# A change to a kernel

A Trainium2 kernel in raw Bass. Each change is traced through the code before it is run; then its result is given, and at the end why.

## The inputs

From the reference program:

~~~python
kernel_name = 'mk_vit_tower_d1_tok_img1024_r4_8304e5'
~~~

The reference program's inputs, by name, type and shape:

~~~text
x: float32 [32, 3, 128, 128]
L0_tok_W: float32 [768, 256]
L0_attn_W_qkv: float32 [256, 3072]
L0_attn_W_out: float32 [1024, 256]
L0_ffn_ln1_g: float32 [256]
L0_ffn_ln1_b: float32 [256]
L0_ffn_ln2_g: float32 [256]
L0_ffn_ln2_b: float32 [256]
L0_ffn_wq: float32 [256, 256]
L0_ffn_bq: float32 [256]
L0_ffn_wk: float32 [256, 256]
L0_ffn_bk: float32 [256]
L0_ffn_wv: float32 [256, 256]
L0_ffn_bv: float32 [256]
L0_ffn_wo: float32 [256, 256]
L0_ffn_bo: float32 [256]
L0_ffn_gate_w: float32 [256, 8]
L0_ffn_gate_b: float32 [8]
L0_ffn_w1: float32 [8, 256, 1024]
L0_ffn_b1: float32 [8, 1024]
L0_ffn_w2: float32 [8, 1024, 256]
L0_ffn_b2: float32 [8, 256]
~~~

## The kernel

This version passes the check below. Parts that the changes do not touch are left out, as marked.

~~~python
from contextlib import ExitStack
import concourse.bass as bass
from concourse import mybir
from concourse.alu_op_type import AluOpType as ALU
F32 = mybir.dt.float32
I32 = mybir.dt.int32
U32 = mybir.dt.uint32
ACT = mybir.ActivationFunctionType
AX_X = mybir.AxisListType.X
P = 128
IMAGES, CHANNELS, IMG, PATCH = 32, 3, 128, 16
GRID = IMG // PATCH
TOKENS = GRID * GRID
HID = 256
KH = HID // P
FEATURES = CHANNELS * PATCH * PATCH
FT = FEATURES // P
GROUP = 4
GROUPS = IMAGES // GROUP
GT = GROUP * TOKENS
FOLD = FEATURES // TOKENS
BANDS = GROUP * CHANNELS * GRID
FEATURE_LOADS = 16 * 2 * GROUP * CHANNELS
TILES = IMAGES * TOKENS // P
HEADS, D1, D2 = 16, 64, 16
PAIRS = HEADS // 2
HD = HEADS * D1
KO = HD // P
EXPERTS, FFN = 8, 1024
KF = FFN // P
SLOT_TILES = TILES + EXPERTS - 1
EPS = 1e-5
KEPT = 2 * HID + 1
NOBODY = 2 * IMAGES * TOKENS
COLUMNS = {"ln1_g": 0, "ln1_b": 2, "ln2_g": 4, "ln2_b": 6, "bq": 8, "bk": 10, "bv": 12, "b1": 14}
ROWS = 14 + EXPERTS * KF
class Part:
    PHASES = {"start": "n", "first": "cn", "body": "cfn", "final": "cf", "last": "f"}
    def __init__(self, kind, i=None):
        self.kind = kind
        self.i = i
        phases = self.PHASES[kind]
        at = {"start": -1, "first": 0, "body": None if i is None else i + 1, "final": GROUPS - 1, "last": GROUPS}[kind]
        self.c = at if "c" in phases else None
        self.f = at - 1 if "f" in phases else None
        self.n = at + 1 if "n" in phases else None
class Ring:
    def __init__(self, nc, ctx, name, uses):
        self.banks = [ctx.enter_context(nc.psum_tensor(f"{name}{b}", [P, 512], F32)) for b in range(2)]
        self.full = [ctx.enter_context(nc.semaphore(f"{name}{b}_full")) for b in range(2)]
        self.emptied = [ctx.enter_context(nc.semaphore(f"{name}{b}_emptied")) for b in range(2)]
        self.uses = {kind: [u for u in uses if u[1] in phases] for kind, phases in Part.PHASES.items()}
        assert all(len(u) % 2 == 0 for u in self.uses.values())
    def _where(self, kind, step):
        return [u[0] for u in self.uses[kind]].index(step)
    def _count(self, kind, b, n=None):
        mine = self.uses[kind][:n][b::2] if n is not None else self.uses[kind][b::2]
        return len(mine), sum(u[2] for u in mine)
    def _before(self, part, b, which):
        start, first, body, final = (self._count(kind, b)[which] for kind in ("start", "first", "body", "final"))
        return {
            "start": 0,
            "first": start,
            "body": start + first + (0 if part.i is None else part.i) * body,
            "final": start + first + (GROUPS - 2) * body,
            "last": start + first + (GROUPS - 2) * body + final,
        }[part.kind]
    def _at(self, part, step, which, inclusive):
        n = self._where(part.kind, step)
        return self._before(part, n % 2, which) + self._count(part.kind, n % 2, n + inclusive)[which]
    def bank(self, part, step):
        return self.banks[self._where(part.kind, step) % 2]
    def wait_empty(self, engine, part, step):
        value = self._at(part, step, 1, 0)
        if not (isinstance(value, int) and value == 0):
            engine.wait_ge(self.emptied[self._where(part.kind, step) % 2], value)
    def wait_full(self, engine, part, step):
        engine.wait_ge(self.full[self._where(part.kind, step) % 2], self._at(part, step, 0, 1))
    def wait_read(self, engine, part, step):
        engine.wait_ge(self.emptied[self._where(part.kind, step) % 2], self._at(part, step, 1, 1))
    def wait_read_in_previous(self, engine, part, step):
        tails = set()
        for kind in {"body": ("first", "body"), "final": ("body",), "last": ("final",)}[part.kind]:
            n = self._where(kind, step)
            tails.add((n % 2, self._count(kind, n % 2)[1] - self._count(kind, n % 2, n + 1)[1]))
        (b, tail), = tails
        engine.wait_ge(self.emptied[b], self._before(part, b, 1) - tail)
    def full_of(self, part, step):
        return self.full[self._where(part.kind, step) % 2]
    def emptied_of(self, part, step):
        return self.emptied[self._where(part.kind, step) % 2]
def vit_tower(nc, x, tok_w, qkv_w, out_w, ln1_g, ln1_b, ln2_g, ln2_b, wq, bq, wk, bk, wv, bv, wo, bo,
              gate_w, gate_b, w1, b1, w2, b2, out):
    ctx = ExitStack()
    with ctx:
        def sb(name, shape, dt=F32, where=ctx):
            return where.enter_context(nc.sbuf_tensor(name, shape, dt))
        def sem(name):
            return ctx.enter_context(nc.semaphore(name))
        slot_rows = nc.dram_tensor("slot_rows", [SLOT_TILES * P, KEPT], F32, kind="Internal").ap()
        kept_all = sb("kept_all", [P, TILES, KEPT])
        logits_all = sb("logits_all", [P, TILES, EXPERTS])
        bo_row = sb("bo_row", [P, HID])
        gate_b_row = sb("gate_b_row", [P, EXPERTS])
        columns = sb("columns", [P, ROWS])
        identity = sb("identity", [P, P])
        earlier = sb("earlier", [P, P])
# ... lines 108 to 118 left out
        def column(name, k, rows=slice(0, P)):
            return columns[rows, COLUMNS[name] + k:COLUMNS[name] + k + 1]
# ... lines 121 to 137 left out
        probsT = sb("probsT", [P, HEADS, P], where=tower)
        h1 = sb("h1", [P, 2, HID], where=tower)
        z = sb("z", [P, 2, HID], where=tower)
        zT = sb("zT", [P, KH, GT], where=tower)
# ... lines 142 to 157 left out
        hnT = sb("hnT", [P, KH, GT], where=tower)
# ... lines 159 to 196 left out
        r_shift = sb("r_shift", [P, EXPERTS], where=experts)
        r_slot = sb("r_slot", [P, TILES], where=experts)
        r_ended = sb("r_ended", [P, SLOT_TILES, EXPERTS - 1], where=experts)
        r_expert = sb("r_expert", [P, SLOT_TILES], where=experts)
        experts.close()
        turn = Ring(nc, ctx, "turn", [
            ("zT0", "c", 1), ("zT1", "c", 1), ("hnT", "f", 1), ("fpT00", "f", 2), ("fpT01", "f", 2),
            ("fpT10", "f", 2), ("fpT11", "f", 2), ("pT00", "c", 2), ("pT01", "c", 2), ("pT10", "c", 2),
            ("pT11", "c", 2), ("z2T", "f", 1)])
        proj = Ring(nc, ctx, "proj", [
            ("qk0", "c", 1), ("qk1", "c", 1), ("qk2", "c", 1), ("qk3", "c", 1), ("fqk0", "f", 1), ("fqk1", "f", 1),
            ("fv0", "f", 1), ("fv1", "f", 1), ("qk4", "c", 1), ("qk5", "c", 1), ("qk6", "c", 1), ("qk7", "c", 1), ("v00", "c", 1),
            ("v01", "c", 1), ("v10", "c", 1), ("v11", "c", 1), ("wo0", "f", 1), ("wo1", "f", 1), ("out0", "c", 1),
            ("gate0", "f", 1), ("gate1", "f", 1), ("tok0", "n", 1), ("tok1", "n", 1), ("out1", "c", 1)])
        score = Ring(nc, ctx, "score", [("fs0", "f", 1), ("fs1", "f", 1), ("fs2", "f", 1), ("fs3", "f", 1),
                                        ("s0", "c", 1), ("s1", "c", 1), ("s2", "c", 1), ("s3", "c", 1)])
        mix = Ring(nc, ctx, "mix", [("fo0", "f", 1), ("fo1", "f", 1), ("o00", "c", 1), ("o01", "c", 1),
                                    ("o10", "c", 1), ("o11", "c", 1)])
        consts_made = sem("consts_made")
        vectors_landed = sem("vectors_landed")
        columns_ready = sem("columns_ready")
        columns_turned = sem("columns_turned")
        rows_landed = sem("rows_landed")
        tok_w_landed = sem("tok_w_landed")
# ... lines 221 to 232 left out
        norm = {n: {s: sem(f"norm_{n}_{s}") for s in ("stats", "moments", "var_eps", "rstd", "out")}
                for n in ("a", "u", "1", "2")}
# ... lines 235 to 266 left out
        def patches_of(n, half):
            at = n * PATCH * PATCH + 1 - half
            return (features[half * TOKENS:(half + 1) * TOKENS, at:at + PATCH * PATCH],
                    patch_rows[n * GRID:(n + 1) * GRID].rearrange("p j r w -> p j (r w)"))
        def of_image(tile, b):
            return tile[:, b // 2, :, b % 2]
        def per_group(per, group, done):
            return group * per + done
        def features_of(group):
            return per_group(FEATURE_LOADS, group, FEATURE_LOADS - FEATURE_LOADS // GROUP)
        block = ctx.enter_context(nc.Block())
        @block.sync
        def _(sync):
            def load_images(g):
                src = x[bass.ds(g * GROUP, GROUP)].rearrange("b c (i r) w -> (b c i) r w", i=GRID)
                sync.dma_start(image_rows[:], src).then_inc(image_landed, 16)
            def load_features(g, channels):
                sync.wait_ge(patch_rows_ready, g + 1)
                for n in channels:
                    for half in range(2):
                        sync.dma_start(*patches_of(n, half)).then_inc(features_landed, 16)
            load_images(0)
            sync.dma_start(tok_w_sb[:], tok_w.rearrange("(t p) h -> p t h", p=P)).then_inc(tok_w_landed, 16)
            for k in range(KH):
                sync.dma_start(qkv_raw[:, k, :], qkv_w[k * P:(k + 1) * P, :]).then_inc(qkv_landed, 16)
            load_features(0, range((GROUP - 1) * CHANNELS))
            sync.dma_start(out_w_sb[:], out_w.rearrange("(c p) h -> p c h", p=P)).then_inc(out_w_landed, 16)
            def next_group(g):
                sync.wait_ge(image_used, g)
                load_images(g)
                load_features(g, range(GROUP * CHANNELS))
            next_group(1)
            sync.wait_ge(empty_row_made, 2)
            sync.dma_start(slot_rows.rearrange("(s p) h -> p s h", p=P),
                           empty_row[:].unsqueeze(1).broadcast_to([P, SLOT_TILES, KEPT])).then_inc(slots_cleared, 16)
            with sync.Fori(2, GROUPS) as g:
                next_group(g)
            def load_expert(e):
                sync.dma_start(expert_w1[:, e], w1[e].rearrange("(k p) f -> p k f", p=P))\
                    .then_inc(expert_landed[e], 16)
                sync.dma_start(expert_w2[:, e], w2[e].rearrange("(c p) h -> p c h", p=P))\
                    .then_inc(expert_landed[e], 16)
            proj.wait_read(sync, Part("final"), "out1")
            for e in range(EXPERTS - 2):
                load_expert(e)
            score.wait_full(sync, Part("last"), "fs3")
            load_expert(EXPERTS - 2)
            for j in range(2):
                proj.wait_read(sync, Part("last"), f"gate{j}")
            sync.wait_ge(normed_kept, TILES)
            def load_slot_tile(s, buffer):
                sync.dma_start(slot_in[:, buffer], slot_rows[bass.ds(s * P, P), :]).then_inc(slot_in_landed[buffer], 16)
            def next_slot_tile(s, buffer):
                sync.wait_ge(slot_inT_full, s + 1)
                sync.wait_ge(slot_based, s + 1)
                load_slot_tile(s + 2, buffer)
            sync.wait_ge(scattered, 16 * TILES)
            load_slot_tile(0, 0)
            sync.dma_start(b2_rows[:], b2.rearrange("e h -> (e h)").partition_broadcast(P)).then_inc(b2_landed, 16)
            load_slot_tile(1, 1)
            load_expert(EXPERTS - 1)
# ... lines 328 to 370 left out
            def root(n, group):
                _, moments, var_eps, rstd = small[n]
                pool.wait_ge(norm[n]["moments"], per_group(2, group, 2))
                pool.tensor_tensor(var_eps[:], moments[:, :, 1], eps[:], ALU.add).then_inc(norm[n]["var_eps"], 1)
                pool.wait_ge(norm[n]["var_eps"], per_group(1, group, 1))
                pool.tensor_tensor(rstd[:], var_eps[:], minus_half[:], ALU.pow).then_inc(norm[n]["rstd"], 1)
            def scale_probs(n, tile, b, group):
                pool.wait_ge(softmax[n]["rsum"], per_group(GROUP, group, b + 1))
                rows = of_image(tile, b)
                pool.tensor_tensor(rows, rows, soft[n][2][:, b].unsqueeze(2).broadcast_to([P, PAIRS, TOKENS]),
                                   ALU.mult).then_inc(softmax[n]["probs"], 1)
            def bo_to_u(part):
                pool.wait_ge(norm["u"]["out"], per_group(2, part.f, 2))
                for j in range(2):
                    pool.tensor_tensor(u_bo[:, j], u[:, j], bo_row[:], ALU.add).then_inc(u_bo_ready, 1)
# ... lines 386 to 397 left out
            def keep_residual(part):
                for j in range(2):
                    proj.wait_read(pool, part, f"wo{j}")
                    pool.tensor_tensor(kept_all[:, bass.ds(part.f * 2 + j, 1), HID:2 * HID], h2[:, j:j + 1], x2[:, j:j + 1],
                                       ALU.add)\
                        .then_inc(residual_kept, 1)
            def keep_normed(part):
                for j in range(2):
                    pool.wait_ge(norm["2"]["out"], per_group(2, part.f, j + 1))
                    pool.tensor_copy(kept_all[:, bass.ds(part.f * 2 + j, 1), 0:HID], z2[:, j:j + 1]).then_inc(normed_kept, 1)
            def work(part):
                c, f, n = part.c, part.f, part.n
                if f is not None:
                    root("u", f)
                    root("1", f)
                    queries_by_head(part, (0, 1, 2))
                    scale_probs("f", fprobs, 0, f)
                    queries_by_head(part, (3,))
                    scale_probs("f", fprobs, 1, f)
                    bo_to_u(part)
                    scale_probs("f", fprobs, 2, f)
                    scale_probs("f", fprobs, 3, f)
                if c is not None:
                    for b in range(GROUP):
                        scale_probs("c", probs, b, c)
                if f is not None:
                    root("2", f)
                    keep_residual(part)
                    keep_normed(part)
                if n is not None:
                    root("a", n)
# ... lines 429 to 457 left out
            def base(s, buffer, pair):
                e = pool.value_load(expert_of[0:1, bass.ds(s, 1)], min_val=0, max_val=EXPERTS - 1)
                pool.wait_ge(slot_in_landed[buffer], (pair + 1) * 16)
                pool.tensor_tensor(slot_base[:, buffer], slot_in[:, buffer, HID:2 * HID], b2_rows[:, bass.ds(e * HID, HID)],
                                   ALU.add)
                pool.tensor_copy(slot_token[:, buffer:buffer + 1], slot_in[:, buffer, 2 * HID:]).then_inc(slot_based, 1)
            def store(s, buffer):
                pool.wait_ge(slot_based, s + 1)
                pool.wait_ge(slot_out_ready, s + 1)
                pool.tensor_tensor(wait_carrier_pool[:, buffer:buffer + 1], eps[:, 0:1], eps[:, 0:1], ALU.add)
                pool.indirect_dma_start(out=out_rows,
                                        out_offset=bass.IndirectOffsetOnAxis(ap=slot_token[:, buffer:buffer + 1], axis=0),
                                        in_=slot_out[:], in_offset=None, bounds_check=IMAGES * TOKENS - 1,
                                        oob_is_err=False).then_inc(slot_out_stored, 16)
# ... lines 472 to 477 left out
            def slot_tile(s, buffer, pair):
                pool.wait_ge(slot_out_stored, 16 * s)
                pool.tensor_tensor(wait_carrier_pool[:, 2 + buffer:3 + buffer], eps[:, 0:1], eps[:, 0:1], ALU.add)
                base(s + 1, 1 - buffer, pair + 1)
                store(s, buffer)
# ... lines 483 to 489 left out
        def _(dve):
            def stats(n, tile, j):
                dve.bn_stats(small[n][0][:, j], tile[:, j]).then_inc(norm[n]["stats"], 1)
            def moments(n, group):
                dve.wait_ge(norm[n]["stats"], per_group(2, group, 2))
                dve.memset(wait_carrier[:], 0.0)
                for j in range(2):
                    dve.bn_aggr(small[n][1][:, j], small[n][0][:, j]).then_inc(norm[n]["moments"], 1)
            def normed(n, dst, src, group):
                dve.wait_ge(norm[n]["rstd"], per_group(1, group, 1))
                for j in range(2):
                    dve.tensor_scalar(dst[:, j], src[:, j], small[n][1][:, j, 0:1], small[n][3][:, j:j + 1],
                                      ALU.subtract, ALU.mult).then_inc(norm[n]["out"], 1)
            def minus_max(n, tile, b, part, step, group):
                score.wait_full(dve, part, step)
                scores = score.bank(part, step)[:].rearrange("p (h t) -> p h t", h=PAIRS)
                dve.tensor_reduce(soft[n][0][:, b], scores, AX_X, ALU.max).then_inc(softmax[n]["max"], 1)
                dve.wait_ge(softmax[n]["max"], per_group(GROUP, group, b + 1))
                dve.tensor_tensor(of_image(tile, b), scores,
                                  soft[n][0][:, b].unsqueeze(2).broadcast_to([P, PAIRS, TOKENS]), ALU.subtract)\
                    .then_inc(score.emptied_of(part, step), 1)
            def row_sums(n, tile, b, group):
                dve.wait_ge(softmax[n]["exp"], per_group(GROUP, group, b + 1))
                dve.tensor_reduce(soft[n][1][:, b], of_image(tile, b), AX_X, ALU.add)\
                    .then_inc(softmax[n]["sum"], 1)
                dve.wait_ge(softmax[n]["sum"], per_group(GROUP, group, b + 1))
                dve.reciprocal(soft[n][2][:, b], soft[n][1][:, b]).then_inc(softmax[n]["rsum"], 1)
            def from_ring(ring, part, step, dst, src):
                ring.wait_full(dve, part, step)
                dve.tensor_copy(dst, src(ring.bank(part, step))).then_inc(ring.emptied_of(part, step), 1)
            def odd_image_blocks(part, steps, dst):
                for g, step in enumerate(steps):
                    turn.wait_full(dve, part, step)
                    src = turn.bank(part, step)[TOKENS:P].rearrange("p (h t) -> p h t", h=8)
                    dve.tensor_copy(dst[TOKENS:P, 8 * g:8 * g + 8, TOKENS:P], src)\
                        .then_inc(turn.emptied_of(part, step), 1)
            def by_patch(g):
                dve.wait_ge(image_landed, 16 * (g + 1))
                dve.tensor_copy(patch_rows[:], image_rows[:].rearrange("p r (j w) -> p j r w", j=GRID))\
                    .then_inc(patch_rows_ready, 1)
            def qk_out(part, m):
                step = f"qk{m}"
                proj.wait_full(dve, part, step)
                bank = proj.bank(part, step)
                dve.tensor_copy(qkT[:, m].rearrange("p s t -> p (s t)"), bank[:]).then_inc(proj.emptied_of(part, step), 1)
            def h2_out(part, j):
                proj.wait_full(dve, part, f"out{j}")
                dve.wait_ge(h1_moved, per_group(1, part.c, 1))
                dve.tensor_tensor(h2[:, j], proj.bank(part, f"out{j}")[:, 0:HID], h2[:, j], ALU.add)\
                    .then_inc(proj.emptied_of(part, f"out{j}"), 1)
            def work(part):
                c, f, n = part.c, part.f, part.n
                if f is not None:
                    proj.wait_read_in_previous(dve, part, "out1")
                    for j in range(2):
                        stats("u", h2, j)
                    moments("u", f)
                    normed("u", u, h2, f)
                    dve.wait_ge(norm["u"]["out"], per_group(2, f, 2))
                    for j in range(2):
                        stats("1", u, j)
# ... lines 551 to 559 left out
                if f is not None:
# ... lines 561 to 563 left out
                    dve.tensor_scalar(fkT[:, 1], bank[:, GT:2 * GT], column("bk", 1), None, ALU.add)\
                        .then_inc(proj.emptied_of(part, "fqk1"), 1)
                    minus_max("f", fprobs, 0, part, "fs0", f)
                if c is not None:
# ... lines 568 to 599 left out
                if f is not None:
                    mix.wait_full(dve, part, "fo1")
                    for k in range(KH):
                        ins = dve.tensor_scalar(foT[:, 1, k], mix.bank(part, "fo1")[:, k * P:(k + 1) * P], column("bv", k),
                                                None, ALU.add)
                    ins.then_inc(mix.emptied_of(part, "fo1"), 1)
                if c is not None:
                    row_sums("c", probs, 3, c)
                    odd_image_blocks(part, ("pT00", "pT01"), probsT)
                if f is not None:
                    for j in range(2):
                        dve.wait_ge(u_bo_ready, per_group(2, f, j + 1))
                        proj.wait_full(dve, part, f"wo{j}")
                        dve.tensor_tensor(x2[:, j], proj.bank(part, f"wo{j}")[:, 0:HID], u_bo[:, j], ALU.add)\
                            .then_inc(proj.emptied_of(part, f"wo{j}"), 1)
                    for j in range(2):
                        proj.wait_read(dve, part, f"wo{j}")
                        stats("2", x2, j)
                    moments("2", f)
                if c is not None:
                    from_ring(mix, part, "o01", oT[:, 0, KO // 2:], lambda bank: bank[:].rearrange("p (a t) -> p a t", t=P))
                    odd_image_blocks(part, ("pT10", "pT11"), probsT)
                if f is not None:
                    normed("2", z2, x2, f)
                if c is not None:
                    from_ring(mix, part, "o11", oT[:, 1, KO // 2:], lambda bank: bank[:].rearrange("p (a t) -> p a t", t=P))
                    h2_out(part, 0)
                if f is not None:
                    for j in range(2):
                        proj.wait_full(dve, part, f"gate{j}")
                        dve.tensor_tensor(logits_all[:, bass.ds(f * 2 + j, 1)],
                                          proj.bank(part, f"gate{j}")[:, 0:EXPERTS].unsqueeze(1),
                                          gate_b_row[:].unsqueeze(1), ALU.add)\
                            .then_inc(proj.emptied_of(part, f"gate{j}"), 1)
                if n is not None:
                    if c is not None:
                        dve.wait_ge(h1_moved, per_group(1, c, 1))
                    from_ring(proj, part, "tok1", h1[:, 1], lambda bank: bank[:, 0:HID])
                    for j in range(2):
                        proj.wait_read(dve, part, f"tok{j}")
                        stats("a", h1, j)
                    moments("a", n)
                    normed("a", z, h1, n)
                if c is not None:
                    h2_out(part, 1)
            by_patch(0)
            dve.wait_ge(qkv_landed, 32)
            by_kind = qkv_raw[:].rearrange("p k (m c s) -> p k s m c", m=PAIRS, s=3)
            for s in range(2):
                dve.tensor_copy(qk_w[:, 0, :, s], by_kind[:, 0, s])
            dve.tensor_copy(v_w[:, 0].rearrange("p (m c) -> p m c", m=PAIRS), by_kind[:, 0, 2]).then_inc(qkv_sorted, 1)
            work(Part("start"))
# ... lines 652 to 662 left out
            def then(ins):
                steps[0] += 1
                ins.then_inc(route, 1)
                dve.wait_ge(route, steps[0])
            last = Part("last")
            for j in range(2):
                proj.wait_read(dve, last, f"gate{j}")
            dve.wait_ge(normed_kept, TILES)
            by_tile = [P, TILES, EXPERTS]
            ranks_of = iota_expert[:].unsqueeze(1).broadcast_to(by_tile)
            then(dve.tensor_reduce(r_max[:], logits_all[:], AX_X, ALU.max))
            then(dve.tensor_tensor(r_cand[:], logits_all[:], r_max[:].unsqueeze(2).broadcast_to(by_tile), ALU.is_lt))
            then(dve.scalar_tensor_tensor(r_cand[:], r_cand[:], float(EXPERTS), ranks_of, ALU.mult, ALU.add))
# ... lines 676 to 704 left out
            def expert(s):
                return dve.value_load(expert_of[0:1, bass.ds(s, 1)], min_val=0, max_val=EXPERTS - 1)
            def rows_in(s):
                turn_bank = turn.banks[0]
                dve.wait_ge(slot_inT_full, s + 1)
                for k in range(KH):
                    ins = dve.tensor_scalar(slot_inT[:, k], turn_bank[:, k * P:(k + 1) * P], column("ln2_g", k),
                                            column("ln2_b", k), ALU.mult, ALU.add)
                ins.then_inc(slot_inT_ready, 1)
            def mid_half(s):
                dve.wait_ge(mid_full[1], s + 1)
                dve.tensor_copy(mid[:, 512:], proj.banks[1][:]).then_inc(mid_ready[1], 1)
            def biases(s):
                dve.tensor_copy(b1_now[:], columns[:, bass.ds(expert(s) * KF + COLUMNS["b1"], KF)]).then_inc(b1_ready, 1)
            def midT_half(s):
                dve.wait_ge(midT_full[1], s + 1)
                dve.wait_ge(b1_ready, s + 1)
                for n in range(KF // 2):
                    c = KF // 2 + n
                    ins = dve.tensor_scalar(midT[:, c], score.banks[1][:, n * P:(n + 1) * P], b1_now[:, c:c + 1], 0.0,
                                            ALU.add, ALU.max)
                ins.then_inc(midT_ready[1], 1)
            def rows_out(s, buffer, first=False):
                dve.wait_ge(slot_out_full, s + 1)
                dve.wait_ge(slot_based, s + 1)
                if not first:
                    dve.wait_ge(slot_out_stored, s * 16)
                dve.tensor_tensor(slot_out[:], mix.banks[0][:, 0:HID], slot_base[:, buffer], ALU.add)\
                    .then_inc(slot_out_ready, 1)
            def slot_tile(s, buffer, first=False, more=True):
                midT_half(s)
                dve.wait_ge(midT_ready[0], s + 1)
                dve.wait_ge(midT_ready[1], s + 1)
                biases(s + 1)
                mid_half(s + 1)
                if more:
                    rows_in(s + 2)
                rows_out(s, buffer, first)
# ... lines 743 to 754 left out
        def _(act):
            def from_ring(ring, part, step, dst, src):
                ring.wait_full(act, part, step)
                act.activation(dst, src(ring.bank(part, step)), ACT.Copy).then_inc(ring.emptied_of(part, step), 1)
            def exps(n, tile, b, part, step, scale):
                score.wait_read(act, part, step)
                act.activation(of_image(tile, b), of_image(tile, b), ACT.Exp, scale=scale).then_inc(softmax[n]["exp"], 1)
            def even_image_blocks(part, steps, dst):
                for g, step in enumerate(steps):
                    turn.wait_full(act, part, step)
                    src = turn.bank(part, step)[0:TOKENS].rearrange("p (h t) -> p h t", h=8)
                    act.activation(dst[0:TOKENS, 8 * g:8 * g + 8, 0:TOKENS], src, ACT.Copy)\
                        .then_inc(turn.emptied_of(part, step), 1)
            def qk_out(part, m):
                step = f"qk{m}"
                proj.wait_full(act, part, step)
                bank = proj.bank(part, step)
                act.activation(qkT[:, m].rearrange("p s t -> p (s t)"), bank[:], ACT.Copy)\
                    .then_inc(proj.emptied_of(part, step), 1)
            def work(part):
                c, f, n = part.c, part.f, part.n
                if c is not None:
                    for j in range(2):
                        from_ring(turn, part, f"zT{j}", zT[:, :, j * P:(j + 1) * P],
                                  lambda bank: bank[:, 0:HID].rearrange("p (k t) -> p k t", k=KH))
                    qk_out(part, 0)
                    qk_out(part, 2)
                if f is not None:
                    turn.wait_full(act, part, "hnT")
                    for k in range(KH):
                        ins = act.activation(hnT[:, k], turn.bank(part, "hnT")[:, k * GT:(k + 1) * GT], ACT.Identity,
                                             scale=column("ln1_g", k), bias=column("ln1_b", k))
                    ins.then_inc(turn.emptied_of(part, "hnT"), 1)
                    proj.wait_full(act, part, "fqk0")
                    bank = proj.bank(part, "fqk0")
                    act.activation(fq[:, 0], bank[:, 0:GT], ACT.Identity, bias=column("bq", 0))
                    act.activation(fkT[:, 0], bank[:, GT:2 * GT], ACT.Identity, bias=column("bk", 0))\
                        .then_inc(proj.emptied_of(part, "fqk0"), 1)
                    for j in range(2):
                        proj.wait_full(act, part, f"fv{j}")
                        by_pair = proj.bank(part, f"fv{j}")[:, 0:HID].rearrange("p (g s d) -> p g s d", s=2, d=D2)
                        pairs = fv_heads[:, j].rearrange("p (g s) (r d) -> p g s r d", s=2, d=D2)
                        for side in range(2):
                            ins = act.activation(pairs[:, :, side, side], by_pair[:, :, side], ACT.Copy)
                        ins.then_inc(proj.emptied_of(part, f"fv{j}"), 1)
                if c is not None:
                    qk_out(part, 4)
# ... lines 802 to 833 left out
                if f is not None:
                    turn.wait_full(act, part, "z2T")
                    for k in range(KH):
                        ins = act.activation(hn2T[:, k], turn.bank(part, "z2T")[:, k * GT:(k + 1) * GT], ACT.Identity,
                                             scale=column("ln2_g", k), bias=column("ln2_b", k))
                    ins.then_inc(turn.emptied_of(part, "z2T"), 1)
                if c is not None:
                    if f is not None:
                        act.wait_ge(residual_kept, per_group(2, f, 2))
                    act.activation(h2[:], h1[:], ACT.Copy).then_inc(h1_moved, 1)
                    from_ring(mix, part, "o10", oT[:, 1, 0:KO // 2], lambda bank: bank[:].rearrange("p (a t) -> p a t", t=P))
                if n is not None:
                    if c is not None:
                        act.wait_ge(h1_moved, per_group(1, c, 1))
                    from_ring(proj, part, "tok0", h1[:, 0], lambda bank: bank[:, 0:HID])
            act.wait_ge(qkv_landed, 32)
            by_kind = qkv_raw[:].rearrange("p k (m c s) -> p k s m c", m=PAIRS, s=3)
            act.activation(qk_w[:, 1, :, 0], by_kind[:, 1, 0], ACT.Copy)
            act.activation(qk_w[:, 1, :, 1], by_kind[:, 1, 1], ACT.Copy).then_inc(qkv_sorted, 1)
            work(Part("start"))
            act.wait_ge(blocks_zero, 1)
            work(Part("first"))
# ... lines 856 to 861 left out
            def mid_half(s):
                act.wait_ge(mid_full[0], s + 1)
                act.activation(mid[:, 0:512], proj.banks[0][:], ACT.Copy).then_inc(mid_ready[0], 1)
            def midT_half(s):
                act.wait_ge(midT_full[0], s + 1)
                act.wait_ge(b1_ready, s + 1)
                for c in range(KF // 2):
                    ins = act.activation(midT[:, c], score.banks[0][:, c * P:(c + 1) * P], ACT.Relu, bias=b1_now[:, c:c + 1])
                ins.then_inc(midT_ready[0], 1)
# ... lines 871 to 876 left out
        def _(pe):
            def group_of(out_ap, pairs):
                for n, (lhsT, rhs) in enumerate(pairs):
                    ins = pe.matmul(out_ap, lhsT, rhs, start=(n == 0), stop=(n == len(pairs) - 1))
                return ins
            def carry_wait(bank):
                pe.matmul(bank[0:32, 0:2], identity[:, 0:32], identity[:, 0:2], start=True, stop=True)
            def tokens(part):
                if part.kind == "start":
                    pe.wait_ge(last_image_landed, FEATURE_LOADS // GROUP)
                pe.wait_ge(features_landed, features_of(part.n))
                for j in range(2):
                    proj.wait_empty(pe, part, f"tok{j}")
                    group_of(proj.bank(part, f"tok{j}")[:, 0:HID],
                             [(by_token[:, j * P:(j + 1) * P, 2 * t], tok_w_sb[:, t]) for t in range(FT)])\
                        .then_inc(proj.full_of(part, f"tok{j}"), 1)
            def turn_rows(part, step, rows, ready, count):
                turn.wait_empty(pe, part, step)
                for j in range(2):
                    pe.wait_ge(ready, per_group(2, count, j + 1))
                    for k in range(KH):
                        ins = pe.transpose(turn.bank(part, step)[:, k * GT + j * P:k * GT + (j + 1) * P],
                                           rows[:, j, k * P:(k + 1) * P], identity[:])
                ins.then_inc(turn.full_of(part, step), 1)
            def turn_z(part):
                for j in range(2):
                    pe.wait_ge(norm["a"]["out"], per_group(2, part.c, j + 1))
                    turn.wait_empty(pe, part, f"zT{j}")
                    for k in range(KH):
                        ins = pe.transpose(turn.bank(part, f"zT{j}")[:, k * P:(k + 1) * P], z[:, j, k * P:(k + 1) * P],
                                           identity[:])
                        if (j, k) == (0, 0):
                            ins.then_inc(image_used, 1)
                    ins.then_inc(turn.full_of(part, f"zT{j}"), 1)
            def qk(part, m):
                step = f"qk{m}"
                if m == 0:
                    for j in range(2):
                        turn.wait_read(pe, part, f"zT{j}")
                proj.wait_empty(pe, part, step)
                for s in range(2):
                    ins = group_of(proj.bank(part, step)[:, s * GT:(s + 1) * GT],
                                   [(qk_w[:, k, m, s], zT[:, k]) for k in range(KH)])
                ins.then_inc(proj.full_of(part, step), 1)
            def values(part, j):
                for half in range(2):
                    step = f"v{j}{half}"
                    proj.wait_empty(pe, part, step)
                    for k in range(KH):
                        ins = pe.matmul(proj.bank(part, step)[:], zT[:, k, j * P:(j + 1) * P],
                                        v_w[:, k, half * 512:(half + 1) * 512], start=(k == 0), stop=(k == KH - 1))
                    ins.then_inc(proj.full_of(part, step), 1)
            def scores(part, b):
                if b == 0:
# ... lines 931 to 935 left out
                for m in range(PAIRS):
                    for rows in (slice(0, D1), slice(D1, 2 * D1)):
                        ins = pe.matmul(score.bank(part, step)[rows, m * TOKENS:(m + 1) * TOKENS],
                                        qkT[rows, m, 0, b * TOKENS:(b + 1) * TOKENS],
                                        qkT[rows, m, 1, b * TOKENS:(b + 1) * TOKENS], start=True, stop=True)
                ins.then_inc(score.full_of(part, step), 1)
            def fscores(part, b):
                pe.wait_ge(fq_heads_ready, per_group(GROUP * KH, part.f, KH * (b + 1)))
                step = f"fs{b}"
                score.wait_empty(pe, part, step)
                for m in range(KH):
                    for g in range(PAIRS // KH):
                        at = (m * PAIRS // KH + g) * TOKENS
                        ins = pe.matmul(score.bank(part, step)[:, at:at + TOKENS],
                                        fq_heads[:, b % 2, m, 2 * g:2 * g + 2].rearrange("p h t -> p (h t)"),
                                        fkT[:, m, b * TOKENS:(b + 1) * TOKENS], start=True, stop=True)
                ins.then_inc(score.full_of(part, step), 1)
            def turn_probs(part, n, tile, j, group):
                pe.wait_ge(softmax[n]["probs"], per_group(GROUP, group, 2 * j + 2))
                for g in range(2):
                    step = f"{'f' if n == 'f' else ''}pT{j}{g}"
                    turn.wait_empty(pe, part, step)
                    for q in range(4):
                        m = 4 * g + q
                        ins = pe.transpose(turn.bank(part, step)[:, q * P:(q + 1) * P],
                                           tile[:, j, m].rearrange("p b t -> p (b t)"), identity[:])
                    ins.then_inc(turn.full_of(part, step), 1)
            def mix_values(part, j):
                for g in range(2):
                    turn.wait_read(pe, part, f"pT{j}{g}")
                    proj.wait_read(pe, part, f"v{j}{g}")
                for g in range(2):
                    step = f"o{j}{g}"
                    mix.wait_empty(pe, part, step)
                    for n in range(8):
                        h = 8 * g + n
                        rows = slice(h % 2 * D1, (h % 2 + 1) * D1)
                        ins = pe.matmul(mix.bank(part, step)[rows, n // 2 * P:(n // 2 + 1) * P],
                                        v_sb[:, j, h * D1:(h + 1) * D1], probsT[:, h], start=True, stop=True)
                    ins.then_inc(mix.full_of(part, step), 1)
# ... lines 976 to 987 left out
            def fout(part, j):
                mix.wait_read(pe, part, f"fo{j}")
                proj.wait_empty(pe, part, f"wo{j}")
                group_of(proj.bank(part, f"wo{j}")[:, 0:HID], [(foT[:, j, k], wo_sb[:, k]) for k in range(KH)])\
                    .then_inc(proj.full_of(part, f"wo{j}"), 1)
            def out_proj(part, j):
                for g in range(2):
                    mix.wait_read(pe, part, f"o{j}{g}")
                proj.wait_empty(pe, part, f"out{j}")
                group_of(proj.bank(part, f"out{j}")[:, 0:HID], [(oT[:, j, k], out_w_sb[:, k]) for k in range(KO)])\
                    .then_inc(proj.full_of(part, f"out{j}"), 1)
            def fqkv(part):
                turn.wait_read(pe, part, "hnT")
                for m in range(KH):
                    proj.wait_empty(pe, part, f"fqk{m}")
                    for s, weights in enumerate((wq_sb, wk_sb)):
                        ins = group_of(proj.bank(part, f"fqk{m}")[:, s * GT:(s + 1) * GT],
                                       [(weights[:, k, m * P:(m + 1) * P], hnT[:, k]) for k in range(KH)])
                    ins.then_inc(proj.full_of(part, f"fqk{m}"), 1)
                for j in range(2):
                    proj.wait_empty(pe, part, f"fv{j}")
                    group_of(proj.bank(part, f"fv{j}")[:, 0:HID],
                             [(hnT[:, k, j * P:(j + 1) * P], wv_sb[:, k]) for k in range(KH)])\
                        .then_inc(proj.full_of(part, f"fv{j}"), 1)
            def gate(part):
                turn.wait_read(pe, part, "z2T")
                for j in range(2):
                    proj.wait_empty(pe, part, f"gate{j}")
                    group_of(proj.bank(part, f"gate{j}")[:, 0:EXPERTS],
                             [(hn2T[:, k, j * P:(j + 1) * P], gate_w_sb[:, k]) for k in range(KH)])\
                        .then_inc(proj.full_of(part, f"gate{j}"), 1)
            def work(part):
                c, f, n = part.c, part.f, part.n
                if c is not None:
                    turn_z(part)
                    for m in range(3):
                        qk(part, m)
                if f is not None:
                    turn_rows(part, "hnT", z1, norm["1"]["out"], f)
                if c is not None:
                    qk(part, 3)
# ... lines 1029 to 1075 left out
                        pe.wait_ge(out_w_landed, 16)
                    out_proj(part, 0)
                if f is not None:
                    turn_rows(part, "z2T", z2, norm["2"]["out"], f)
                if c is not None:
                    mix_values(part, 1)
                if f is not None:
                    gate(part)
                if n is not None:
                    tokens(part)
                if c is not None:
                    out_proj(part, 1)
            pe.wait_ge(consts_made, 3)
            pe.wait_ge(tok_w_landed, 16)
            work(Part("start"))
            pe.wait_ge(qkv_sorted, 3)
            first = Part("first")
            work(first)
            for g in range(2):
                turn.wait_read(pe, first, f"pT1{g}")
            pe.wait_ge(vectors_landed, 128)
            pe.transpose(turn.banks[0][:, 0:ROWS], vector_rows[:], identity[0:ROWS, 0:ROWS]).then_inc(columns_turned, 1)
            pe.wait_ge(columns_ready, 1)
            pe.wait_ge(small_w_landed, 80)
            with pe.Fori(0, GROUPS - 2) as i:
                work(Part("body", i))
# ... lines 1102 to 1108 left out
            def expert(s):
                return pe.value_load(expert_of[0:1, bass.ds(s, 1)], min_val=0, max_val=EXPERTS - 1)
            def turn_in(s, buffer, pair):
                pe.wait_ge(slot_in_landed[buffer], (pair + 1) * 16)
                for k in range(KH):
                    ins = pe.transpose(turn.banks[0][:, k * P:(k + 1) * P], slot_in[:, buffer, k * P:(k + 1) * P],
                                       identity[:])
                ins.then_inc(slot_inT_full, 1)
            def up(s, e):
                pe.wait_ge(experts_resident, e + 1)
                pe.wait_ge(slot_inT_ready, s + 1)
                for half in range(2):
                    group_of(proj.banks[half][:],
                             [(slot_inT[:, k], expert_w[:, bass.ds(e, 1), k * FFN + half * 512:k * FFN + (half + 1) * 512])
                              for k in range(KH)]).then_inc(mid_full[half], 1)
            def turn_mid(s):
                for half in range(2):
                    pe.wait_ge(mid_ready[half], s + 1)
                    for n in range(KF // 2):
                        at = (half * KF // 2 + n) * P
                        ins = pe.transpose(score.banks[half][:, n * P:(n + 1) * P], mid[:, at:at + P], identity[:])
                    ins.then_inc(midT_full[half], 1)
            def down(s, e):
                for half in range(2):
                    pe.wait_ge(midT_ready[half], s + 1)
                group_of(mix.banks[0][:, 0:HID],
                         [(midT[:, c], expert_w[:, bass.ds(e, 1), KH * FFN + c * HID:KH * FFN + (c + 1) * HID])
                          for c in range(KF)]).then_inc(slot_out_full, 1)
# ... lines 1137 to 1139 left out
            def slot_tile(s, buffer, pair):
                turn_mid(s)
                up(s + 1, expert(s + 1))
                turn_in(s + 2, buffer, pair + 1)
                down(s, expert(s))
# ... lines 1145 to 1153 left out
_INS = ["x", "L0_tok_W", "L0_attn_W_qkv", "L0_attn_W_out", "L0_ffn_ln1_g", "L0_ffn_ln1_b", "L0_ffn_ln2_g",
        "L0_ffn_ln2_b", "L0_ffn_wq", "L0_ffn_bq", "L0_ffn_wk", "L0_ffn_bk", "L0_ffn_wv", "L0_ffn_bv", "L0_ffn_wo",
        "L0_ffn_bo", "L0_ffn_gate_w", "L0_ffn_gate_b", "L0_ffn_w1", "L0_ffn_b1", "L0_ffn_w2", "L0_ffn_b2"]
def kernel(**inputs):
# ... lines 1158 to 1162 left out
    for name in _INS:
        a = np.ascontiguousarray(inputs[name])
        arrays[f"in_{name}"] = a
        args.append(nc.dram_tensor(f"in_{name}", a.shape, mybir.dt.from_np(a.dtype), kind="ExternalInput").ap())
    args.append(nc.dram_tensor("tower_out", (IMAGES, TOKENS, HID), F32, kind="ExternalOutput").ap())
# ... lines 1168 to 1171 left out
~~~

## The check

Each version is built for the chip and then run in the instruction-level simulator with its race detector on. The run must end, and the outputs must be finite and agree with the reference within bounds. A version can fail by a data race, a semaphore race, a deadlock, NaN or inf, wrong values, a read of memory that it has not written, or a refusal by the build. The simulator fills memory that was never written with NaN and refuses most reads of bytes that still belong to an earlier tile.

## Change 1, to the kernel above

~~~diff
--- before.py
+++ after.py
@@ -80,7 +80,7 @@
         engine.wait_ge(self.emptied[self._where(part.kind, step) % 2], self._at(part, step, 1, 1))
     def wait_read_in_previous(self, engine, part, step):
         tails = set()
-        for kind in {"body": ("first", "body"), "final": ("body",), "last": ("final",)}[part.kind]:
+        for kind in {"first": ("start",), "body": ("first", "body"), "final": ("body",), "last": ("final",)}[part.kind]:
             n = self._where(kind, step)
             tails.add((n % 2, self._count(kind, n % 2)[1] - self._count(kind, n % 2, n + 1)[1]))
         (b, tail), = tails
@@ -200,18 +200,18 @@
         r_expert = sb("r_expert", [P, SLOT_TILES], where=experts)
         experts.close()
         turn = Ring(nc, ctx, "turn", [
-            ("zT0", "c", 1), ("zT1", "c", 1), ("hnT", "f", 1), ("fpT00", "f", 2), ("fpT01", "f", 2),
+            ("hnT", "f", 1), ("fpT00", "f", 2), ("fpT01", "f", 2),
             ("fpT10", "f", 2), ("fpT11", "f", 2), ("pT00", "c", 2), ("pT01", "c", 2), ("pT10", "c", 2),
-            ("pT11", "c", 2), ("z2T", "f", 1)])
+            ("pT11", "c", 2), ("z2T", "f", 1), ("zT0", "n", 1), ("zT1", "n", 1)])
         proj = Ring(nc, ctx, "proj", [
             ("qk0", "c", 1), ("qk1", "c", 1), ("qk2", "c", 1), ("qk3", "c", 1), ("fqk0", "f", 1), ("fqk1", "f", 1),
             ("fv0", "f", 1), ("fv1", "f", 1), ("qk4", "c", 1), ("qk5", "c", 1), ("qk6", "c", 1), ("qk7", "c", 1), ("v00", "c", 1),
             ("v01", "c", 1), ("v10", "c", 1), ("v11", "c", 1), ("wo0", "f", 1), ("wo1", "f", 1), ("out0", "c", 1),
-            ("gate0", "f", 1), ("gate1", "f", 1), ("tok0", "n", 1), ("tok1", "n", 1), ("out1", "c", 1)])
+            ("tok0", "n", 1), ("tok1", "n", 1), ("out1", "c", 1)])
         score = Ring(nc, ctx, "score", [("fs0", "f", 1), ("fs1", "f", 1), ("fs2", "f", 1), ("fs3", "f", 1),
                                         ("s0", "c", 1), ("s1", "c", 1), ("s2", "c", 1), ("s3", "c", 1)])
         mix = Ring(nc, ctx, "mix", [("fo0", "f", 1), ("fo1", "f", 1), ("o00", "c", 1), ("o01", "c", 1),
-                                    ("o10", "c", 1), ("o11", "c", 1)])
+                                    ("o10", "c", 1), ("o11", "c", 1), ("gate0", "f", 1), ("gate1", "f", 1)])
         consts_made = sem("consts_made")
         vectors_landed = sem("vectors_landed")
         columns_ready = sem("columns_ready")
@@ -312,7 +312,7 @@
             score.wait_full(sync, Part("last"), "fs3")
             load_expert(EXPERTS - 2)
             for j in range(2):
-                proj.wait_read(sync, Part("last"), f"gate{j}")
+                mix.wait_read(sync, Part("last"), f"gate{j}")
             sync.wait_ge(normed_kept, TILES)
             def load_slot_tile(s, buffer):
                 sync.dma_start(slot_in[:, buffer], slot_rows[bass.ds(s * P, P), :]).then_inc(slot_in_landed[buffer], 16)
@@ -537,6 +537,13 @@
                 dve.wait_ge(h1_moved, per_group(1, part.c, 1))
                 dve.tensor_tensor(h2[:, j], proj.bank(part, f"out{j}")[:, 0:HID], h2[:, j], ALU.add)\
                     .then_inc(proj.emptied_of(part, f"out{j}"), 1)
+            def logits_out(part):
+                for j in range(2):
+                    mix.wait_full(dve, part, f"gate{j}")
+                    dve.tensor_tensor(logits_all[:, bass.ds(part.f * 2 + j, 1)],
+                                      mix.bank(part, f"gate{j}")[:, 0:EXPERTS].unsqueeze(1),
+                                      gate_b_row[:].unsqueeze(1), ALU.add)\
+                        .then_inc(mix.emptied_of(part, f"gate{j}"), 1)
             def work(part):
                 c, f, n = part.c, part.f, part.n
                 if f is not None:
@@ -604,8 +611,8 @@
                                                 None, ALU.add)
                     ins.then_inc(mix.emptied_of(part, "fo1"), 1)
                 if c is not None:
+                    odd_image_blocks(part, ("pT00", "pT01"), probsT)
                     row_sums("c", probs, 3, c)
-                    odd_image_blocks(part, ("pT00", "pT01"), probsT)
                 if f is not None:
                     for j in range(2):
                         dve.wait_ge(u_bo_ready, per_group(2, f, j + 1))
@@ -622,15 +629,8 @@
                 if f is not None:
                     normed("2", z2, x2, f)
                 if c is not None:
+                    h2_out(part, 0)
                     from_ring(mix, part, "o11", oT[:, 1, KO // 2:], lambda bank: bank[:].rearrange("p (a t) -> p a t", t=P))
-                    h2_out(part, 0)
-                if f is not None:
-                    for j in range(2):
-                        proj.wait_full(dve, part, f"gate{j}")
-                        dve.tensor_tensor(logits_all[:, bass.ds(f * 2 + j, 1)],
-                                          proj.bank(part, f"gate{j}")[:, 0:EXPERTS].unsqueeze(1),
-                                          gate_b_row[:].unsqueeze(1), ALU.add)\
-                            .then_inc(proj.emptied_of(part, f"gate{j}"), 1)
                 if n is not None:
                     if c is not None:
                         dve.wait_ge(h1_moved, per_group(1, c, 1))
@@ -642,6 +642,8 @@
                     normed("a", z, h1, n)
                 if c is not None:
                     h2_out(part, 1)
+                if f is not None:
+                    logits_out(part)
             by_patch(0)
             dve.wait_ge(qkv_landed, 32)
             by_kind = qkv_raw[:].rearrange("p k (m c s) -> p k s m c", m=PAIRS, s=3)
@@ -666,7 +668,7 @@
                 dve.wait_ge(route, steps[0])
             last = Part("last")
             for j in range(2):
-                proj.wait_read(dve, last, f"gate{j}")
+                mix.wait_read(dve, last, f"gate{j}")
             dve.wait_ge(normed_kept, TILES)
             by_tile = [P, TILES, EXPERTS]
             ranks_of = iota_expert[:].unsqueeze(1).broadcast_to(by_tile)
@@ -774,9 +776,6 @@
             def work(part):
                 c, f, n = part.c, part.f, part.n
                 if c is not None:
-                    for j in range(2):
-                        from_ring(turn, part, f"zT{j}", zT[:, :, j * P:(j + 1) * P],
-                                  lambda bank: bank[:, 0:HID].rearrange("p (k t) -> p k t", k=KH))
                     qk_out(part, 0)
                     qk_out(part, 2)
                 if f is not None:
@@ -846,6 +845,9 @@
                     if c is not None:
                         act.wait_ge(h1_moved, per_group(1, c, 1))
                     from_ring(proj, part, "tok0", h1[:, 0], lambda bank: bank[:, 0:HID])
+                    for j in range(2):
+                        from_ring(turn, part, f"zT{j}", zT[:, :, j * P:(j + 1) * P],
+                                  lambda bank: bank[:, 0:HID].rearrange("p (k t) -> p k t", k=KH))
             act.wait_ge(qkv_landed, 32)
             by_kind = qkv_raw[:].rearrange("p k (m c s) -> p k s m c", m=PAIRS, s=3)
             act.activation(qk_w[:, 1, :, 0], by_kind[:, 1, 0], ACT.Copy)
@@ -900,7 +902,7 @@
                 ins.then_inc(turn.full_of(part, step), 1)
             def turn_z(part):
                 for j in range(2):
-                    pe.wait_ge(norm["a"]["out"], per_group(2, part.c, j + 1))
+                    pe.wait_ge(norm["a"]["out"], per_group(2, part.n, j + 1))
                     turn.wait_empty(pe, part, f"zT{j}")
                     for k in range(KH):
                         ins = pe.transpose(turn.bank(part, f"zT{j}")[:, k * P:(k + 1) * P], z[:, j, k * P:(k + 1) * P],
@@ -912,7 +914,7 @@
                 step = f"qk{m}"
                 if m == 0:
                     for j in range(2):
-                        turn.wait_read(pe, part, f"zT{j}")
+                        turn.wait_read_in_previous(pe, part, f"zT{j}")
                 proj.wait_empty(pe, part, step)
                 for s in range(2):
                     ins = group_of(proj.bank(part, step)[:, s * GT:(s + 1) * GT],
@@ -1012,14 +1014,13 @@
             def gate(part):
                 turn.wait_read(pe, part, "z2T")
                 for j in range(2):
-                    proj.wait_empty(pe, part, f"gate{j}")
-                    group_of(proj.bank(part, f"gate{j}")[:, 0:EXPERTS],
+                    mix.wait_empty(pe, part, f"gate{j}")
+                    group_of(mix.bank(part, f"gate{j}")[:, 0:EXPERTS],
                              [(hn2T[:, k, j * P:(j + 1) * P], gate_w_sb[:, k]) for k in range(KH)])\
-                        .then_inc(proj.full_of(part, f"gate{j}"), 1)
+                        .then_inc(mix.full_of(part, f"gate{j}"), 1)
             def work(part):
                 c, f, n = part.c, part.f, part.n
                 if c is not None:
-                    turn_z(part)
                     for m in range(3):
                         qk(part, m)
                 if f is not None:
@@ -1079,12 +1080,14 @@
                     turn_rows(part, "z2T", z2, norm["2"]["out"], f)
                 if c is not None:
                     mix_values(part, 1)
-                if f is not None:
-                    gate(part)
                 if n is not None:
                     tokens(part)
                 if c is not None:
                     out_proj(part, 1)
+                if n is not None:
+                    turn_z(part)
+                if f is not None:
+                    gate(part)
             pe.wait_ge(consts_made, 3)
             pe.wait_ge(tok_w_landed, 16)
             work(Part("start"))
@@ -1092,7 +1095,7 @@
             first = Part("first")
             work(first)
             for g in range(2):
-                turn.wait_read(pe, first, f"pT1{g}")
+                turn.wait_read(pe, first, f"zT{g}")
             pe.wait_ge(vectors_landed, 128)
             pe.transpose(turn.banks[0][:, 0:ROWS], vector_rows[:], identity[0:ROWS, 0:ROWS]).then_inc(columns_turned, 1)
             pe.wait_ge(columns_ready, 1)
~~~

### Trace

1. The hunks in order.
   - `wait_read_in_previous` gains a "first" entry.
   - turn: zT0/zT1 move to the end, phase "n". proj loses gate0/gate1. mix gains them at its end, phase "f".
   - sync and DVE router waits on gates move from proj to mix.
   - DVE: new `logits_out`, placed after `h2_out(part, 1)`. `row_sums` 3 and `odd_image_blocks` pT0x swap. `h2_out(0)` and the o11 copy swap.
   - ACT: zT copies move to the end, after tok0.
   - PE: `turn_z` uses part.n and runs after `out_proj(1)`; `qk` waits on the previous part; `gate` goes last. After "first", the wait is on zT{g}.

2. Ring parity and order. turn by kind:
   - start: zT0, zT1 (2).
   - first: pT00, pT01, pT10, pT11, zT0, zT1 (6).
   - body: hnT, fpT00, fpT01, fpT10, fpT11, pT00, pT01, pT10, pT11, z2T, zT0, zT1 (12).
   - final: 10.
   - last: hnT, four fpT, z2T (6).
   
   All are even. proj: start 2; first qk0-7, v×4, out0, tok0, tok1, out1 = 16; body 22; final 20; last fqk0, fqk1, fv0, fv1, wo0, wo1 = 6. mix: first 4, body 8, final 8, last 4. The assertion holds.

3. Does each ring's list order match PE issue order? In turn, body z2T is turned before `mix_values(1)`, and zT after `out_proj(1)`, so z2T, zT0, zT1 agrees. In proj: out0, tok0, tok1, out1 agrees. In mix: o10, o11 (`mix_values(1)`), then gate0, gate1 at the end agrees. The order of mix fo and o is unchanged.

4. Does `wait_read_in_previous` unpack a single tail for zT? zT0:
   - start: n=0, bank 0 increments 1, inclusive 1, tail 0.
   - first: n=4, bank 0 entries pT00, pT10, zT0 = 5, tail 0.
   - body: n=10, bank 0, last of its parity, tail 0.
   
   zT1 gives (1,0) everywhere. For "body" the set {(0,0)} is single. The value for first is `_before(first)` = 1; for body i it is 1+5+i*body. Final uses "body"; fine. `qk` never runs in last, where c is None.
   For out1 in DVE: first n=15, bank 1, tail 0; body n=21, tail 0; final n=19. Kind "last" uses final: tail 0. Single.

5. Bank 0 body sum: hnT 1, fpT01 2, fpT11 2, pT01 2, pT11 2, zT0 1 lie at indices 0,2,4,6,8,10. So bank 0 = 10 and bank 1 (fpT00, fpT10, pT00, pT10, z2T, zT1) = 10. Every count is computed symbolically, so readers and writers agree. z2T sits at index 9.

6. Can z be overwritten while `turn_z` reads it? DVE's `normed("a", z, ...)` for n+1 happens a part later. It follows DVE waits for qk and scores of that part, which PE issues after `turn_z`; PE matmuls complete in program order. Ordered through full semaphores such as proj tok1 of that part.

7. Can zT be overwritten by the new ACT copies while `values` still reads it for the present part? The ACT copy waits for turn full of zT0, incremented by a PE transpose issued after `out_proj(1)`, later than all qk and values matmuls. PE completes in order, so the overwrite is safe. `values` needs zT read-landed: qk m=0 waited for both zT copies, and later instructions on PE follow.

8. `image_used` and features: the increment comes from the first transpose of `turn_z`. Formerly it came in part c with `sync.wait_ge(image_used, g)` in `next_group(g)`. Count: start part now yields 1 after tokens(0); next_group(1) needs 1. `image_used` g means turn_z of group g-1 is done, hence tokens(g-1) done. tokens(g) follows in the next part, waiting on features. Still consistent; by_patch's reading of image_rows for g-1 precedes z through DVE order. The last increment total is 8, from n=0..7.

9. Deadlock in start: PE tokens(0), then turn_z(0) waits norm a out 1. DVE in start: tok1 copy, stats, moments, normed. Pool root("a",0). ACT copies tok0, then zT. For `tokens`, tok0 copy by ACT precedes the zT wait. ACT's first `qkv_sorted` work precedes `work(start)`. Nothing circular.

10. Body end on each engine.
    - PE: mix_values(1), tokens, out_proj(1), turn_z, gate.
    - DVE: o01, pT10/pT11, normed 2, h2_out(0), o11, tok1, stats a, moments, normed a, h2_out(1), logits.
    - ACT: z2T, h1_moved, o10, tok0, zT.
    
    `h2_out(0)` waits for out0 (PE before z2T turn) and h1_moved. ACT h1_moved waits for z2T copy, which needs PE z2T turn (needs normed 2, already issued). fine. `out_proj(1)` waits o10, o11 reads: ACT o10 and DVE o11, both ahead of waits on out1. tokens: tok0 empty needs proj reads two uses earlier. body proj indices: out0 is 18, tok0 19, tok1 20, out1 21. tok0 (bank 1) needs wo1 read; tok1 (bank 0) needs out0 read, which DVE does without needing tok. out1 (bank 1) needs tok0 read by ACT, after o10. turn_z needs normed a: DVE reaches it after tok1, and stats wait for tok0 by ACT. No cycle. gate needs mix bank free: o10 and o11 reads, done; z2T read done.

11. DVE swap of row_sums 3 and pT0x: does pT00 need anything from row_sums 3? `turn_probs` j=0 waits for probs count 2, i.e. rsum of b=0,1. Pool's scale of b=3 waits rsum 3, later. turn pT00 empties need fpT reads. PE `turn_probs` j=1 needs rsum 3; pT10 comes after. PE order between pT00 and pT10 is partly unprinted; pT00 precedes pT10 by the ring order. The pool scale order: f all four, then c, then root 2. Root 2 follows scaling of c b=3, still satisfied before `moments("2")` results are needed.

12. h1 overwrites: DVE waits h1_moved before tok1; unchanged. h2 hazards: `h2_out(0)` earlier is still after h1_moved. In the next part, DVE's `proj.wait_read_in_previous(out1)` covers h2_out(1) in value 20..; does it cover h2_out(0)? out0's emptied is on bank 0 in body (index 18), out1's on bank 1. `stats("u", h2, 0)` reads h2 row 0 written by `h2_out(0)` on DVE. DVE waits for out1's emptied count, and its own queue is strict FIFO, so h2_out(0) is earlier than the waited instruction; the wait closes both rows.

13. ACT lost its wait on zT at part start. What did it cover? The h1 copy to h2 reads `h1[:, 1]`, written by DVE. The new copy at the previous part's end waits zT full, which follows normed a, which follows that write. The overwrite of `h1[:, 0]` against normed a's read is covered by the same wait. h2's WAR is covered by `residual_kept`.

14. hn2T is the hnT buffer: ACT rewrites it in the next part after hnT full and again after z2T full, and the transposes of both come after `gate` on PE. Next use of mix bank 0 is fo0 (or o00), whose cumulative empty count includes gate0's increment by DVE.

15. After "first", PE overwrites turn bank 0 with vector rows. Its last use is zT0 (index 4), read by ACT. The new wait has value 1+5=6 on bank 0 and 6 on bank 1. This closes the hazard, and ACT reaches those copies without needing columns.

16. Tail: expert loads 0-5 start after out1 of final. In final, gate now follows out1, but it reads hn2T and writes logits_all, both still needed in "last", so they could not safely lie under those loads even before. z and zT are finished: final has no n. The loads after `load_expert(EXPERTS - 2)` and the router wait on mix gate reads of "last", and DVE order puts the wo reads earlier. `up` into proj banks follows slot_inT_ready, downstream of the router.

17. Unprinted: parts of PE `work`, `scores`, `fmix_values`, and the lines before the expert loop. No printed user of proj gate or of `turn.wait_read` on zT in the same part remains.

18. Weighing: the riskiest new access is ACT's write of zT at the end of a part while the current group's matmuls read it. It is closed by `ring.wait_full(act, part, step)` on transposes issued after `out_proj(part, 1)`, with matmuls completing in program order. No cycle, parity error or uncovered overwrite was found; a pass is forecast.

Verdict before the run: it passes the check (chance of passing: 86 in 100).

### Result

The version passed the check.

## Why change 1 passed

A near version failed with a data race:

~~~text
PsumBankConflict: PSUM bank conflict (core 0): Activation READ(turn0) and the earlier PE WRITE(turn0) both use PSUM bank 0, partitions 0-31, and nothing orders them: the earlier instruction is PE instruction #205 and engine Activation is only synchronized with PE instructions through #202.
Prior Instruction I-2167 :  PE Matmult wait:S[vectors_landed]>=128 out=[dt.float32@turn0_set:[[512, 128], [1, 78]]] in=[dt.float32@identity_set:[[128, 78], [1, 78]], dt.float32@vector_rows_set:[[128, 78], [1, 128]]] start_tensor_calc=True stop_tensor_calc=True is_transpose=True tile_size=(128, 128) tile_position=(0, 0)  update:S[columns_turned]++1
[cut]
~~~

From that version to this one:

~~~diff
--- before.py
+++ after.py
@@ -1096,5 +1096,5 @@
             work(first)
             for g in range(2):
-                turn.wait_read(pe, first, f"pT1{g}")
+                turn.wait_read(pe, first, f"zT{g}")
             pe.wait_ge(vectors_landed, 128)
             pe.transpose(turn.banks[0][:, 0:ROWS], vector_rows[:], identity[0:ROWS, 0:ROWS]).then_inc(columns_turned, 1)
~~~

The risky spot is the one-off column transpose after `work(first)`, which writes `turn.banks[0]` without a `wait_empty`. In the passing kernel the last `turn` uses of "first" were pT10 and pT11, so waiting on `pT1{g}` freed both banks. The change puts zT0 and zT1 after them.

Bank 0's `emptied` count is 1 after "start", 5 after pT10 and 6 only after ACT copies zT0. Bank 1 counts the same way. `turn.wait_read(pe, first, f"zT{g}")` waits for 6.

The near version kept `f"pT1{g}"`, so it waited for 5, which says nothing about ACT's zT0 copy. The message names the PE Matmult with `wait:S[vectors_landed]>=128` as the write to turn0. Its other party is an Activation read of turn0, synchronized with PE only through #202 while the write is #205. That read is likely the zT0 copy, since the one differing line is the wait for it.

The counts come from the `Ring` code and the conflict from the message. The Trainium skill's PSUM page likewise says that engines must be kept apart by semaphore per bank and quadrant.

On a chip. No chip run of this version is shown, and a pass in the simulator leaves that open.

The trace in hindsight. The forecast was right. Step 15 decided it: it put zT0 at index 4 as the bank's last use and counted 1+5=6 on each bank, which recounts correctly and is exactly what the near version lacked. Step 18 ranked the zT overwrite as riskiest instead; step 7 closes that one soundly.

Step 14 is slightly false: "fo0 (or o00)". Every part after one with a gate use has phase f, so inside the ring fo0 always comes next on mix bank 0; the conclusion stands. Step 8 is slightly false too: `image_used` is incremented by the first transpose of `turn_z`, so it does not show that `turn_z` is done; that `tokens` of the group is done still follows from PE order. Step 17 is false in its last clause: the change itself adds `turn.wait_read(pe, first, f"zT{g}")`, a same-part read wait on zT, which step 15 relies on.

Steps 3, 10 and 11 lean on partly unprinted PE `work` for the order of the probability transposes, as step 17 admits. The pass settles in the simulator the doubts over parity, deadlock and the moved gates.

To carry over. When uses are moved to the end of a shared PSUM bank ring, check each write to a bank that bypasses the ring's own empty wait: its hand-written wait must cover the bank's new last reader, directly or through what follows that reader, and a wait on the ring's own semaphore needs its value recounted.
